# A change to a kernel

A Trainium2 kernel in raw Bass. Each change is traced through the code before it is run; then its result is given, and at the end why.

## The inputs

The reference program's inputs, by name, type and shape:

~~~text
x: float32 [128, 32, 256]
ctx_2048: float32 [128, 257, 256]
mask_Bx1xSxS_fk0: float32 [128, 1, 32, 32]
L0_xattn_q_w: float32 [256, 256]
L0_xattn_q_b: float32 [256]
L0_xattn_k_w: float32 [256, 256]
L0_xattn_k_b: float32 [256]
L0_xattn_v_w: float32 [256, 256]
L0_xattn_v_b: float32 [256]
L0_xattn_k_img_w: float32 [256, 256]
L0_xattn_k_img_b: float32 [256]
L0_xattn_v_img_w: float32 [256, 256]
L0_xattn_v_img_b: float32 [256]
L0_xattn_o_w: float32 [256, 256]
L0_xattn_o_b: float32 [256]
L0_xattn_norm_q_w: float32 [256]
L0_xattn_norm_k_w: float32 [256]
L0_xattn_norm_k_img_w: float32 [256]
L0_attn_wq: float32 [256, 256]
L0_attn_wk: float32 [256, 256]
L0_attn_wv: float32 [256, 256]
L0_attn_wout: float32 [256, 256]
L0_attn_lambda_q1: float32 [64]
L0_attn_lambda_q2: float32 [64]
L0_attn_lambda_k1: float32 [64]
L0_attn_lambda_k2: float32 [64]
L0_attn_subln_weight: float32 [128]
L0_ffn_weight1: bfloat16 [704, 256]
L0_ffn_weight2: bfloat16 [704, 256]
L0_ffn_weight3: bfloat16 [256, 704]
L1_xattn_Wq: float32 [256, 256]
L1_xattn_Wk: float32 [256, 256]
L1_xattn_Wv: float32 [256, 256]
L1_xattn_Wo: float32 [256, 256]
L1_xattn_gate: float32 [1, 32, 1, 1]
L1_attn_Wq: float32 [256, 256]
L1_attn_Wk: float32 [256, 256]
L1_attn_Wv: float32 [256, 256]
L1_attn_Wo: float32 [256, 256]
L1_ffn_Wg: float32 [8, 256, 256]
L1_ffn_Wu: float32 [8, 256, 256]
L1_ffn_Wd: float32 [8, 256, 256]
L1_ffn_Wr: float32 [256, 8]
L1_ffn_temperature: float32 [1]
~~~

## The kernel

This version passes the check below. Parts that the changes do not touch are left out, as marked.

~~~python
from contextlib import ExitStack
import numpy as np
import concourse.bass as bass
from concourse import mybir
P = 128
D = 256
L = 32
K = 257
B = 128
CHUNKS = B * L // P
EXPERTS = 8
F32 = mybir.dt.float32
# ... lines 13 to 16 left out
C_IDENT = 0
C_FOLD = C_IDENT + P
# ... lines 19 to 21 left out
C_CAUSAL = C_OWN + 4
C_LOWER = C_CAUSAL + L
# ... lines 24 to 30 stand in the diff
CONST_COLS = C_SIN1 + 2 * D
LAMBDA_INIT = 0.8 - 0.6 * float(np.exp(-0.3 * 12))
def rope_table():
    inv = 1.0 / 10000.0 ** (np.arange(0, 64, 2).astype(np.float64) / 64)
    ang = np.repeat(np.outer(np.arange(P) % L, inv), 2, axis=1)
    sign = np.tile([-1.0, 1.0], 32)
    return np.stack([np.tile(np.cos(ang), (1, 8)), np.tile(np.sin(ang) * sign, (1, 8))], 1).astype(np.float32)
# ... lines 38 to 40 left out
def constants():
    c = np.zeros((P, CONST_COLS), np.float32)
    p, f = np.arange(P), np.arange(D)
    c[:, C_IDENT:C_IDENT + P] = np.eye(P)
    c[:, C_FOLD:C_FOLD + L] = p[:, None] % L == np.arange(L)
    c[:, C_HEAD16:C_HEAD16 + 4] = (p[:, None] % 64) // 16 == np.arange(4)
# ... lines 47 to 54 stand in the diff
    sign = np.array([-1.0] * 4 + [1.0] * 4, np.float32)
    c[:, C_COS1:C_COS1 + 2 * D] = np.tile(np.cos(ang), (1, 64))
    c[:, C_SIN1:C_SIN1 + 2 * D] = np.tile(np.sin(ang) * sign, (1, 64))
    c[:, C_CAUSAL:C_CAUSAL + L] = np.where(np.arange(L) > (p % 2 * 16 + p % L // 2)[:, None], -1e30, 0.0)
# ... lines 59 to 62 left out
def ge(eng, sem, count):
    if not isinstance(count, int) or count > 0:
        eng.wait_ge(sem, count)
class At:
# ... lines 67 to 70 left out
    def b(self, d=0):
        return (self.o + d) % 4
    def chunk(self, d=0):
        return self.i + (self.o + d) // 4
    def live(self, d=0):
        return not isinstance(self.i, int) or 0 <= self.n(d) < B
    def live_chunk(self, d=0):
        return not isinstance(self.i, int) or 0 <= self.chunk() + d < CHUNKS
    def count(self, d, per=1, of=0):
        if isinstance(self.i, int):
            return max(min(self.n(d) + 1, B) * per - of, 0)
        return self.i * (4 * per) + ((self.o + d + 1) * per - of)
# ... lines 83 to 86 left out
    def chunks(self, d, per=1, of=0):
        if isinstance(self.i, int):
            return max(min(self.chunk() + d + 1, CHUNKS) * per - of, 0)
        return self.i * per + ((self.o // 4 + d + 1) * per - of)
# ... lines 91 to 103 left out
BLOCK = 64
SUPER = 32
WEIGHTS = FF * D
def code_steps():
# ... lines 108 to 110 left out
    return np.concatenate([np.tile(begin[turn], (P, 1)), np.tile(height[turn], (P, 1))], 1).astype(np.float32)
def image_attention(nc, io):
    x_in, x_out = io["x_in"], io["x_out"]
    HEAD = 16
    T = 4
    FIRST, TURNS = -4, CHUNKS - 2
    with ExitStack() as stack:
        def sb(name, shape, dt=F32):
            return stack.enter_context(nc.sbuf_tensor(f"{name}_i", shape, dt))
        def pb(name):
            return stack.enter_context(nc.psum_tensor(f"{name}_i", [P, 512], F32))
        def sem(name):
            return nc.alloc_semaphore(f"{name}_i")
        used_cols = C_LAST1
        const = sb("const", [P, used_cols])
        ident = const[:, C_IDENT:C_IDENT + P]
        pair = const[:, C_PAIR:C_PAIR + 2]
# ... lines 128 to 134 left out
        ones = sb("ones", [P, 1])
# ... lines 136 to 138 left out
        sq, sq_sum = sb("sq", [P, 2, 2 * P]), sb("sq_sum", [P, 2 * P])
        k_ms, k_inv = sb("k_ms", [P, 2]), sb("k_inv", [P, 2])
# ... lines 141 to 144 left out
        v_last_all, v_last_raw, v_last = sb("v_last_all", [P, D]), sb("v_last_raw", [P, D]), sb("v_last", [P, D])
        q_bd = [sb(f"q_bd{j}", [P, 2, 2, L]) for j in range(2)]
# ... lines 147 to 154 stand in the diff
        stats, mean_var, var_eps, inv_std = sb("stats", [P, 6]), sb("mean_var", [P, 2]), sb("var_eps", [P, 1]), sb("inv_std", [P, 1])
# ... lines 156 to 160 left out
        a_ps, b_ps, c_ps, out_ps = pb("a_ps"), pb("b_ps"), pb("c_ps"), pb("out_ps")
        out_heads = out_ps[:, 0:P].rearrange("p (f h q) -> p f h q", f=2, h=2)
        loaded, const_ready, last_stored = sem("loaded"), sem("const_ready"), sem("last_stored")
        waited, pool_waited = sem("waited"), sem("pool_waited")
        ctx_in = [sem(f"ctx_in{j}") for j in range(4)]
        x_tok_in, x_res_in, v_last_in, stored = sem("x_tok_in"), sem("x_res_in"), sem("v_last_in"), sem("stored")
        first_full, first_out, first_ss, first_ms, first_inv, first_row = (sem(f"first_{n}") for n in ("full", "out", "ss", "ms", "inv", "row"))
        k_full, k_raw_ready, sq_ready, sq_sum_ready = sem("k_full"), sem("k_raw_ready"), sem("sq_ready"), sem("sq_sum_ready")
        tail_full, k_ms_ready, k_inv_ready, row_full, k_ready = sem("tail_full"), sem("k_ms_ready"), sem("k_inv_ready"), sem("row_full"), sem("k_ready")
        v_full, v_ready = sem("v_full"), sem("v_ready")
        item_full = [sem(f"{n}_full") for n in ("y", "xn_t", "q", "q_t")]
        xn_t_ready, q_raw, q_ss_ready, q_ms_ready, q_inv_ready, qn_ready, q_t_ready, y_ready = (
# ... lines 173 to 182 stand in the diff
        nf_steps = sb("nf_steps", [S, 128])
# ... lines 184 to 201 left out
            return (None, xn_t_ready, q_raw, q_t_ready)[b], at.chunks(1)
# ... lines 203 to 209 stand in the diff
        def _(sp):
            def load_ctx(at, d):
                sp.dma_start(ctx_t[at.b(d)][:, :, :], io["ctx_t"][bass.ds(at.n(d), 1), :, :].rearrange("o (c p) k -> p (o c) k", p=P)).then_inc(ctx_in[at.b(d)], 16)
            sp.dma_start(x_tok[:, :], x_in[0:P, :]).then_inc(x_tok_in, 16)
            sp.dma_start(const[:, 0:used_cols], io["const"][:, 0:used_cols]).then_inc(loaded, 16)
# ... lines 215 to 219 left out
            sp.dma_start(q_b[:, :], io["q_b"].rearrange("(a n) -> a n", a=1).broadcast_to([P, D])).then_inc(loaded, 16)
            sp.dma_start(o_b[:, :], io["o_b"].rearrange("(a n) -> a n", a=1).broadcast_to([P, D])).then_inc(loaded, 16)
# ... lines 222 to 224 left out
                sp.dma_start(nf_w[:, n * SUPER:n * SUPER + SUPER, :], io[f"weight{n + 1}"].rearrange("(s k) b -> s k b", s=S)).then_inc(nf_loaded, 16)
# ... lines 226 to 232 stand in the diff
                    if at.live_chunk():
                        ge(sp, bias_added, at.chunks(-1))
                        sp.dma_start(x_res[:, :], x_in[bass.ds(at.chunk() * P, P), :]).then_inc(x_res_in, 16)
                if at.b() == 1:
                    if at.live_chunk(2):
                        ge(sp, xn_ready, at.chunks(1))
# ... lines 239 to 246 stand in the diff
                if at.b() == 0 and at.live_chunk(-1):
                    sp.wait_ge(y_ready, at.chunks(-1))
                    sp.dma_start(x_out[bass.ds((at.chunk() - 1) * P, P), :], y_tok[:, :]).then_inc(stored, 16)
# ... lines 250 to 256 left out
        def _(pe):
# ... lines 258 to 277 left out
            def slot(at):
                if at.live(2):
                    if at.live(-1):
                        pe.wait_ge(turn_read[0], at.count(-1))
                    else:
                        ge(pe, k_raw_ready, at.count(1))
# ... lines 284 to 290 stand in the diff
                    last.then_inc(row_full, 1)
# ... lines 292 to 319 left out
                if at.live():
# ... lines 321 to 326 left out
                    for i in range(T):
                        last = pe.transpose(c_ps[:, i * P:i * P + P], probs[:, i, P:2 * P], ident)
                    last.then_inc(turned[1], 1)
                if has_tail(at):
                    if has_item(at):
# ... lines 332 to 344 stand in the diff
                    last.then_inc(tail_full, 1)
# ... lines 346 to 354 left out
                if at.live():
                    ge(pe, out_read, at.count(-1))
                    pe.wait_ge(turn_read[0], at.count(0))
                    pe.wait_ge(turn_read[1], at.count(0))
# ... lines 359 to 372 stand in the diff
        def _(act):
# ... lines 374 to 397 left out
        def _(pool):
            pool.wait_ge(const_ready, 1)
            pool.wait_ge(first_ms, 1)
            pool.tensor_tensor(k_last_inv[:, :], k_last_ms[:, :], half[:, 0:1], ALU.pow).then_inc(first_inv, 1)
# ... lines 402 to 414 stand in the diff
                        pool.tensor_tensor(v_last[:, :], v_last_raw[:, :], last_rows, ALU.mult).then_inc(v_last_ready, 1)
                if at.live(2):
                    pool.wait_ge(sq_ready, at.count(2))
                    pool.tensor_tensor(sq_sum[:, :], sq[:, 0, :], sq[:, 1, :], ALU.add).then_inc(sq_sum_ready, 1)
# ... lines 419 to 429 left out
                if at.live(2):
                    pool.wait_ge(k_ms_ready, at.count(2))
                    pool.tensor_tensor(k_inv[:, :], k_ms[:, :], half[:, :], ALU.pow).then_inc(k_inv_ready, 1)
            every_slot(pool, FIRST, TURNS, slot)
# ... lines 434 to 441 stand in the diff
            dve.sem_inc(nf_step, 4 * NF_CODED[0])
            dve.wait_ge(loaded, 16 * N_LOADS)
            dve.scalar_tensor_tensor(out=qk_w[:, :], in0=cols[:, 4:6], scalar=float(HEAD) ** -0.5, in1=cols[:, 6:8], op0=ALU.mult, op1=ALU.mult).then_inc(dve_step, 1)
            dve.wait_ge(first_full, 1)
            dve.tensor_tensor(k_last_raw[:, :, :], a_ps[:, 0:2 * P].rearrange("p (f n) -> p f n", f=2), k_b.unsqueeze(2).broadcast_to([P, 2, B]), ALU.add).then_inc(dve_step, 1)
# ... lines 447 to 459 left out
            def nf4(at):
# ... lines 461 to 476 left out
                if g in NF_CODED if fixed else thirds[0] is not None:
                    third = (g - NF_CODED[0]) // 8 if fixed else thirds[0]
                    own = slice(third * SUPER, third * SUPER + SUPER)
# ... lines 480 to 524 left out
            def product(n):
                own = slice(n * SUPER, n * SUPER + SUPER)
                dve.tensor_tensor(nf_code[:, own, :], nf_code[:, own, :], nf_scaler[:, n, :].unsqueeze(2).broadcast_to([S, SUPER, BLOCK]), ALU.mult).then_inc(nf_done, 1)
            def slot(at):
# ... lines 529 to 578 left out
                if at.b() == 1:
                    nf4(at)
                if has_tail(at):
# ... lines 582 to 591 stand in the diff
                        dve.tensor_reduce(neg_max[:, i:i + 1], s_ps[i][:, 0:K], AX.X, ALU.max, negate=True).then_inc(max_ready, 1)
                if at.live():
                    b = at.b()
# ... lines 595 to 601 stand in the diff
                    for o in range(1, 5):
# ... lines 603 to 611 left out
def adapter_attention(nc, io):
    x_in, x_out = io["x_in"], io["x_out"]
    HEAD = 8
    T = 8
    N = K + L
    FIRST, TURNS = -6, CHUNKS - 3
    with ExitStack() as stack:
        def sb(name, shape, dt=F32):
            return stack.enter_context(nc.sbuf_tensor(f"{name}_a", shape, dt))
        def pb(name, shape=(P, 512)):
            return stack.enter_context(nc.psum_tensor(f"{name}_a", list(shape), F32))
        def sem(name):
            return nc.alloc_semaphore(f"{name}_a")
        const = sb("const", [P, CONST_COLS])
        ident = const[:, C_IDENT:C_IDENT + P]
        head_rows = const[:, C_HEAD8:C_HEAD8 + 4]
# ... lines 628 to 634 left out
        v_last_all, v_last_raw, v_last = sb("v_last_all", [P, D]), sb("v_last_raw", [P, D]), sb("v_last", [P, D])
        q_bd = [sb(f"q_bd{j}", [P, 2, 4, L]) for j in range(2)]
        neg_max, row_sum, inv_sum, gated = sb("neg_max", [P, T]), sb("row_sum", [P, T]), sb("inv_sum", [P, T]), sb("gated", [P, T])
# ... lines 638 to 645 stand in the diff
        self_t = sb("self_t", [P, 2, P])
        v_bd = [sb(f"v_bd{j}", [P, 2, P]) for j in range(2)]
        own = sb("own", [P, 2, 4, L])
        attn_t = sb("attn_t", [P, 2, P])
# ... lines 650 to 655 left out
        a_ps, b_ps, c_ps, out_ps = pb("a_ps"), pb("b_ps"), pb("c_ps"), pb("out_ps")
        loaded, const_ready, last_stored = sem("loaded"), sem("const_ready"), sem("last_stored")
        waited, pool_waited, sp_waited = sem("waited"), sem("pool_waited"), sem("sp_waited")
        ctx_in, mask_in = [sem(f"ctx_in{j}") for j in range(4)], [sem(f"mask_in{j}") for j in range(4)]
        x_tok_in, x_res_in, v_last_in, stored = sem("x_tok_in"), sem("x_res_in"), sem("v_last_in"), sem("stored")
# ... lines 661 to 663 left out
        y_full, qk_full, qk_t_full, v_self_full = (sem(f"{n}_full") for n in ("y", "qk", "qk_t", "v_self"))
# ... lines 665 to 671 stand in the diff
        out_done, out_read, attn_ready = sem("out_done"), sem("out_read"), sem("attn_ready")
        ln_step, inv_step, self_step, sum_step, rope_step = (sem(n) for n in ("ln_step", "inv_step", "self_step", "sum_step", "rope_step"))
# ... lines 674 to 676 left out
        def _(sp):
# ... lines 678 to 687 left out
            for h in range(4):
                sp.dma_start(gate[32 * h:32 * h + 32, :], io["gate"][h:h + 1, :].broadcast_to([32, T])).then_inc(loaded, 16)
            for n in range(4):
                load_ctx(At(0, n), 0)
                load_mask(At(0, n), 0)
# ... lines 693 to 705 stand in the diff
                if at.live(5) and at.live(1):
# ... lines 707 to 728 left out
        def _(pe):
# ... lines 730 to 761 left out
            def slot(at):
# ... lines 763 to 773 left out
                    last.then_inc(v_full, 1)
# ... lines 775 to 781 stand in the diff
                elif at.b() == 1 and at.live_chunk(1):
                    pe.wait_ge(xn_t_ready, at.chunks(1))
                    for c in range(2):
                        last = pe.matmul(b_ps[:, :], xn_t[:, c, :], w_qk[:, c, :], start=c == 0, stop=c == 1)
# ... lines 786 to 791 left out
                elif at.b() == 3:
# ... lines 793 to 796 left out
                    if at.live_chunk(2):
                        pe.wait_ge(xn_ready, at.chunks(2))
                        for c in range(2):
                            last = pe.transpose(b_ps[:, D + c * P:D + c * P + P], xn[:, c * P:c * P + P], ident)
                    if at.live_chunk(1) or at.live_chunk(2):
                        last.then_inc(v_self_full, 1)
                if at.live():
# ... lines 804 to 812 stand in the diff
                    wait_item(at)
                    turn(b_ps, 1, 1)
                if at.live(1):
                    pe.wait_ge(exp_done, at.count(1, T, 4))
# ... lines 817 to 823 stand in the diff
                    keys(c_ps, ctx_t[at.b(2)], 2 * P).then_inc(k_full, 1)
                if at.live(1):
# ... lines 826 to 834 left out
                        wait_item(at)
# ... lines 836 to 850 stand in the diff
                        for r in range(2):
                            turned_p = probs_t1[r] if f else probs_t0[at.b() % 2][r]
                            for g in range(4):
                                last = pe.matmul(out_ps[32 * g:32 * g + 32, f * P:f * P + P], v[at.b() % 2][:, r, f * P + 32 * g:f * P + 32 * g + 32],
# ... lines 855 to 858 left out
        def _(act):
# ... lines 860 to 869 left out
            def slot(at):
# ... lines 871 to 894 left out
                if at.live(1):
# ... lines 896 to 899 left out
                    copy_turn(at, 0, 1, b_ps)
            every_slot(act, FIRST, TURNS, slot)
# ... lines 902 to 912 stand in the diff
                    pool.wait_ge(inv_ready, at.count(0, 2))
                    pool.sem_inc(pool_waited, 1)
                    normalize(b, 1)
                    pool.wait_ge(self_inv_ready, at.count(0))
                    pool.tensor_tensor(self_p[:, :, :], self_e[:, :, :], self_inv[:, :].unsqueeze(2).broadcast_to([P, T, L]), ALU.mult).then_inc(self_p_ready, 1)
                    if b == 0:
                        ge(pool, out_done, at.count(-1))
                        pool.wait_ge(v_last_in, at.chunks(0, 64))
                        pool.tensor_tensor(v_last[:, :], v_last_raw[:, :], last_rows, ALU.mult).then_inc(v_last_ready, 1)
# ... lines 922 to 928 stand in the diff
                    pool.tensor_tensor(q_bd[b % 2][:, :, :, :], q_t[:, :, b * L:b * L + L].unsqueeze(2).broadcast_to([P, 2, 4, L]),
                                       head_rows.unsqueeze(1).unsqueeze(3).broadcast_to([P, 2, 4, L]), ALU.mult).then_inc(q_bd_ready, 1)
# ... lines 931 to 936 left out
        def _(dve):
# ... lines 938 to 946 stand in the diff
            dve.wait_ge(first_full, 2)
            dve.tensor_copy(v_last_all[:, :], b_ps[:, 0:D]).then_inc(first_out, 1)
            dve.wait_ge(first_out, 2)
            def maxima(at, f):
                dve.wait_ge(scores_done, at.count(1, T, 4 - 4 * f))
# ... lines 952 to 956 left out
            def weights(at, f):
                t = slice(4 * f, 4 * f + 4)
                dve.wait_ge(exp_done, at.count(1, T, 4 - 4 * f))
                dve.reciprocal(inv_sum[:, t], row_sum[:, t]).then_inc(inv_step, 1)
                dve.wait_ge(inv_step, at.count(1, 2, 1 - f))
                dve.tensor_tensor(gated[:, t], inv_sum[:, t], gate[:, t], ALU.mult).then_inc(inv_ready, 1)
            def select(at):
# ... lines 964 to 972 stand in the diff
# ... lines 973 to 986 left out
                if at.b() == 0 and at.live_chunk(-1):
# ... lines 988 to 990 left out
# ... lines 991 to 998 stand in the diff
# ... lines 999 to 1031 left out
class TurnRing:
# ... lines 1033 to 1040 left out
        at = self.items.index((stage, n))
# ... lines 1042 to 1051 left out
    def out(self, t, stage, n, back=0):
        own = self.of_stage[stage]
# ... lines 1054 to 1059 left out
        last = isinstance(t, int) and t == self.turns - 1 and stage not in self.ahead
# ... lines 1061 to 1067 left out
class Ring:
# ... lines 1069 to 1073 left out
        at = self.items.index((stage, n))
# ... lines 1075 to 1077 left out
    def out(self, i, stage, n, back=0):
        own = self.of_stage[stage]
        return i * len(own) + (own.index(n) + 1 + len(own) * (1 - back))
    def before(self, i, stage, n):
        at = self.items.index((stage, n)) - self.banks
        return self.items[at][0], self.out(i, *self.items[at], back=at < 0)
def differential_attention(nc, io):
# ... lines 1085 to 1090 left out
    with ExitStack() as stack:
        def sb(name, shape, dt=F32):
            return stack.enter_context(nc.sbuf_tensor(f"{name}_d", shape, dt))
        def lanes(name, shape):
            return [sb(f"{name}{a}", shape) for a in range(LANES)]
        def sem(name):
            return nc.alloc_semaphore(f"{name}_d")
        const = sb("const", [P, C_FOLD])
        rope = sb("rope", [P, 2, 2 * D])
        same = sb("same", [P, P])
        ident = const[:, C_IDENT:C_IDENT + P]
# ... lines 1102 to 1113 left out
        neg_max, row_sum, inv_sum = lanes("neg_max", [P, 4]), lanes("row_sum", [P, 4]), lanes("inv_sum", [P, 4])
        probs, diff, diff_t = lanes("probs", [P, 4, P]), lanes("diff", [P, 2, P]), lanes("diff_t", [P, 2, P])
        squares = sb("squares", [P, 2, P])
        ss, ms, inv_rms = lanes("ss", [P, 2]), lanes("ms", [P, 2]), lanes("inv_rms", [P, 2])
        attn, attn_t, y = lanes("attn", [P, 2, P]), lanes("attn_t", [P, 2, P]), lanes("y", [P, D])
        bank = [stack.enter_context(nc.psum_tensor(f"bank{n}_d", [P, 512], F32)) for n in range(8)]
        loaded, waited, const_ready, lam_ready, lam_done = sem("loaded"), sem("waited"), sem("const_ready"), sem("lam_ready"), sem("lam_done")
# ... lines 1121 to 1126 left out
        step, ln_step = sem("dve_step"), sem("ln_step")
# ... lines 1128 to 1323 left out
            def normalize(t):
                for a in range(LANES):
                    dve.wait_ge(x_in_sem[a], t * 16 + 16)
                    last = dve.bn_stats(stats[a][:, :], x_tok[a][:, :])
                last.then_inc(ln_step, 1)
                dve.wait_ge(ln_step, t * 2 + 1)
                dve.sem_inc(waited, 1)
                for a in range(LANES):
                    last = dve.bn_aggr(mean_var[a][:, :], stats[a][:, :])
                last.then_inc(ln_step, 1)
                dve.wait_ge(ln_step, t * 2 + 2)
                for a in range(LANES):
                    dve.tensor_scalar(var_eps[a][:, :], mean_var[a][:, 1:2], 1e-5, None, ALU.add).then_inc(ln_dve, 1)
                for a in range(LANES):
                    dve.wait_ge(ln_pool, n_of(t, a))
                    dve.tensor_scalar(xn[a][:, :], x_tok[a][:, :], mean_var[a][:, 0:1], inv_std[a][:, :], ALU.subtract, ALU.mult).then_inc(xn_ready, 1)
# ... lines 1340 to 1392 left out
def gated_feed_forward(nc, io):
# ... lines 1394 to 1398 left out
    with ExitStack() as stack:
        def sb(name, shape, dt=F32):
            return stack.enter_context(nc.sbuf_tensor(f"{name}_g", shape, dt))
        def lanes(name, shape):
            return [sb(f"{name}{a}", shape) for a in range(LANES)]
        def sem(name):
            return nc.alloc_semaphore(f"{name}_g")
        ident = sb("ident", [P, P])
# ... lines 1407 to 1419 left out
        loaded, waited, const_ready, w_turned, w_ready = sem("loaded"), sem("waited"), sem("const_ready"), sem("w_turned"), sem("w_ready")
# ... lines 1421 to 1543 left out
            def normalize(i):
                for a in range(LANES):
                    dve.wait_ge(x_in_sem[a], i * 16 + 16)
                    last = dve.bn_stats(stats[a][:, :], x_tok[a][:, :])
                last.then_inc(step, 1)
                dve.wait_ge(step, i * 2 + 1)
                dve.sem_inc(waited, 1)
                for a in range(LANES):
                    last = dve.bn_aggr(mean_var[a][:, :], stats[a][:, :])
                last.then_inc(step, 1)
                dve.wait_ge(step, i * 2 + 2)
                for a in range(LANES):
                    dve.tensor_scalar(var_eps[a][:, :], mean_var[a][:, 1:2], 1e-5, None, ALU.add).then_inc(ln_dve, 1)
                for a in range(LANES):
                    dve.wait_ge(ln_pool, i * LANES + (a + 1))
                    dve.tensor_scalar(xn[a][:, :], x_tok[a][:, :], mean_var[a][:, 0:1], inv_std[a][:, :], ALU.subtract, ALU.mult).then_inc(xn_ready, 1)
# ... lines 1560 to 1580 left out
    def live(self, d=0):
        return not isinstance(self.i, int) or 0 <= self.n(d) < self.turns
# ... lines 1583 to 1596 left out
        def sb(name, shape, dt=F32):
            return stack.enter_context(nc.sbuf_tensor(f"{name}_r", shape, dt))
        def sem(name):
            return nc.alloc_semaphore(f"{name}_r")
        const = sb("const", [P, C_LOWER])
        ident, causal = const[:, C_IDENT:C_IDENT + P], const[:, C_CAUSAL:C_CAUSAL + L]
# ... lines 1603 to 1610 left out
        scores, probs, probs_t = ([sb(f"{n}{a}", [P, HEADS * L]) for a in range(LANES)] for n in ("scores", "probs", "probs_t"))
        neg_max = [sb(f"neg_max{a}", [P, HEADS]) for a in range(LANES)]
        inv_sum = sb("inv_sum", [P, G, HEADS])
        attn, attn_t = sb("attn", [P, LANES, G, 4, HD]), sb("attn_t", [P, LANES, 2, P])
# ... lines 1615 to 1620 left out
        loaded, zeroed, const_ready = sem("loaded"), sem("zeroed"), sem("const_ready")
# ... lines 1622 to 1627 left out
        weighed_full, inv_ready, weighed_out, attn_ready, out_full, y_ready = (
            sem(n) for n in ("weighed_full", "inv_ready", "weighed_out", "attn_ready", "out_full", "y_ready"))
# ... lines 1630 to 1830 left out
            def normalize(t):
                if t.live(1):
                    dve.wait_ge(xt_full, t.done(1, 2))
                dve.wait_ge(ln_pool, t.done(2))
                for a in range(LANES):
                    dve.tensor_scalar(xn[:, a, :], x_tok[:, a, :], mean_var[:, a, 0:1], inv_std[:, a:a + 1], ALU.subtract, ALU.mult).then_inc(xn_ready, 1)
# ... lines 1837 to 1889 left out
def routed_experts(nc, io):
    N, E, TILES = LANES * P, EXPERTS, D // P
# ... lines 1892 to 1897 left out
    with ExitStack() as stack:
        def sb(name, shape, dt=F32):
            return stack.enter_context(nc.sbuf_tensor(f"{name}_e", shape, dt))
        def lanes(name, shape):
            return [sb(f"{name}{a}", shape) for a in range(LANES)]
        def sem(name):
            return nc.alloc_semaphore(f"{name}_e")
        ident, lower = sb("ident", [P, P]), sb("lower", [P, E * E])
# ... lines 1906 to 1917 left out
        loaded, waited, const_ready = sem("loaded"), sem("waited"), sem("const_ready")
# ... lines 1919 to 1923 left out
        ln_dve, ln_pool, xn_ready, step, ln_step = sem("ln_dve"), sem("ln_pool"), sem("xn_ready"), sem("dve_step"), sem("ln_step")
# ... lines 1925 to 2024 left out
        def _(dve):
# ... lines 2026 to 2037 left out
            def normalize(i):
                for a in range(LANES):
                    dve.wait_ge(x_in_sem[a], i * 16 + 16)
                    last = dve.bn_stats(stats[a][:, :], x_tok[a][:, :])
                last.then_inc(ln_step, 1)
                dve.wait_ge(ln_step, i * 2 + 1)
                dve.sem_inc(waited, 1)
                for a in range(LANES):
                    last = dve.bn_aggr(mean_var[a][:, :], stats[a][:, :])
                last.then_inc(ln_step, 1)
                dve.wait_ge(ln_step, i * 2 + 2)
                for a in range(LANES):
                    dve.tensor_scalar(var_eps[a][:, :], mean_var[a][:, 1:2], 1e-5, None, ALU.add).then_inc(ln_dve, 1)
                for a in range(LANES):
                    dve.wait_ge(ln_pool, i * LANES + (a + 1))
                    dve.tensor_scalar(xn[a][:, :], x_tok[a][:, :], mean_var[a][:, 0:1], inv_std[a][:, :], ALU.subtract, ALU.mult).then_inc(xn_ready, 1)
# ... lines 2054 to 2129 left out
def six_layers(nc, io):
    def buffer(name, shape, dt=F32):
        return nc.dram_tensor(name, shape, dt, kind="Internal").ap()
    x = [io["x"], *(buffer(f"x_after_{n}", (B * L, D)) for n in range(5)), io["out"]]
    turned = {f"w{n}": buffer(f"nf4_w{n}", (WEIGHTS // BLOCK, BLOCK), BF16) for n in (1, 2, 3)}
    scratch = {"scratch_v": buffer("scratch_v", (B * L, D)), **{f"scratch_{s}": buffer(f"scratch_{s}", (CHUNKS // LANES, 2, P, LANES * P)) for s in "qk"}}
    def layer(prefix, n, **more):
        own = {name[len(prefix):]: ap for name, ap in io.items() if name.startswith(prefix)}
        return {"const": io["const"], "ctx_t": io["ctx_t"], "ctx_last": io["ctx_last"], "x_in": x[n], "x_out": x[n + 1], **own, **more}
    def phase(build, *args):
        with nc.cleanup_on_exit():
# ... lines 2141 to 2150 stand in the diff
    import concourse.bacc as bacc
    from concourse.bass_utils import run_bass_kernel_spmd
    given = {name: np.asarray(a) for name, a in inputs.items()}
# ... lines 2154 to 2171 left out
    io = {name[3:]: nc.dram_tensor(name, a.shape, mybir.dt.from_np(a.dtype), kind="ExternalInput").ap() for name, a in arrays.items()}
    io["out"] = nc.dram_tensor("out", (B * L, D), F32, kind="ExternalOutput").ap()
# ... lines 2174 to 2176 left out
~~~

## The check

Each version is built for the chip and then run in the instruction-level simulator with its race detector on. The run must end, and the outputs must be finite and agree with the reference within bounds. A version can fail by a data race, a semaphore race, a deadlock, NaN or inf, wrong values, a read of memory that it has not written, or a refusal by the build. The simulator fills memory that was never written with NaN and refuses most reads of bytes that still belong to an earlier tile.

## Change 1, to the kernel above

~~~diff
--- before.py
+++ after.py
@@ -24,7 +24,9 @@
 C_ROWS16 = C_LOWER + EXPERTS ** 2
 C_ROWS8 = C_ROWS16 + 8
 C_PAIR = C_ROWS8 + 16
-C_LAST0 = C_PAIR + 2
+C_BATCH16 = C_PAIR + 2
+C_BATCH8 = C_BATCH16 + 4
+C_LAST0 = C_BATCH8 + 4
 C_LAST1 = C_LAST0 + D
 C_COS1 = C_LAST1 + D
 C_SIN1 = C_COS1 + 2 * D
@@ -47,8 +49,10 @@
     c[:, C_HEAD8:C_HEAD8 + 4] = (p[:, None] % 32) // 8 == np.arange(4)
     c[:, C_OWN:C_OWN + 4] = p[:, None] // 32 == np.arange(4)
     c[:, C_PAIR:C_PAIR + 2] = (p[:, None] % 32) // 16 == np.arange(2)
-    c[:, C_LAST0:C_LAST0 + D] = p[:, None] % 32 == f // 32 % 4
-    c[:, C_LAST1:C_LAST1 + D] = p[:, None] % 32 == f // 32
+    c[:, C_BATCH16:C_BATCH16 + 4] = p[:, None] % 32 // 4 == np.arange(4)
+    c[:, C_BATCH8:C_BATCH8 + 4] = p[:, None] % 32 // 8 == np.arange(4)
+    c[:, C_LAST0:C_LAST0 + D] = (p[:, None] % 32 < 16) & (p[:, None] // 64 * 8 + p[:, None] % 4 * 2 + p[:, None] // 32 % 2 == f // 16)
+    c[:, C_LAST1:C_LAST1 + D] = p[:, None] % 8 * 4 + p[:, None] // 32 == f // 8
     inv = 1.0 / 10000.0 ** (np.arange(0, 8, 2, dtype=np.float32) / 8)
     ang = np.outer(np.arange(L, dtype=np.float32), inv)
     ang = np.concatenate([ang, ang], -1)[p % L]
@@ -147,8 +151,8 @@
         neg_max, row_sum, inv_sum = sb("neg_max", [P, T]), sb("row_sum", [P, T]), sb("inv_sum", [P, T])
         probs = sb("probs", [P, T, K])
         probs_t = [sb(f"probs_t{r}", [P, 4 * P]) for r in range(2)]
-        p_last = [sb(f"p_last{b}", [P, P]) for b in range(4)]
-        p_last_t = sb("p_last_t", [P, P])
+        batch_rows = const[:, C_BATCH16:C_BATCH16 + 4]
+        p_last, p_last_t, p_rows = sb("p_last", [P, L]), sb("p_last_t", [P, L]), sb("p_rows", [P, 4, L])
         own = sb("own", [P, 2, L])
         attn_t = sb("attn_t", [P, 2, P])
         x_tok, x_res, res_bias, y_tok = (sb(n, [P, D]) for n in ("x_tok", "x_res", "res_bias", "y_tok"))
@@ -173,10 +177,10 @@
             sem(n) for n in ("xn_t_ready", "q_raw", "q_ss_ready", "q_ms_ready", "q_inv_ready", "qn_ready", "q_t_ready", "y_ready"))
         bias_added, ln_dve, ln_pool, xn_ready, v_last_ready = sem("bias_added"), sem("ln_dve"), sem("ln_pool"), sem("xn_ready"), sem("v_last_ready")
         q_bd_ready, scores_done, max_ready, exp_done, inv_ready = sem("q_bd_ready"), sem("scores_done"), sem("max_ready"), sem("exp_done"), sem("inv_ready")
-        probs_ready, p_last_ready, p_last_t_ready = sem("probs_ready"), sem("p_last_ready"), sem("p_last_t_ready")
+        probs_ready, p_last_ready, p_last_t_ready, p_rows_ready = sem("probs_ready"), sem("p_last_ready"), sem("p_last_t_ready"), sem("p_rows_ready")
         turned, turn_read = [sem("turned0"), sem("turned1")], [sem("turn_read0"), sem("turn_read1")]
         out_done, out_read = sem("out_done"), sem("out_read")
-        dve_step, ln_step, own_step = sem("dve_step"), sem("ln_step"), sem("own_step")
+        dve_step, ln_step, own_step, attn_step = sem("dve_step"), sem("ln_step"), sem("own_step"), sem("attn_step")
         S = WEIGHTS // (BLOCK * SUPER)
         PIECE = 4
         nf_w, nf_code = sb("nf_w", [S, 3 * SUPER, BLOCK], BF16), sb("nf_code", [S, 3 * SUPER, BLOCK], BF16)
@@ -203,7 +207,7 @@
         def has_item(at):
             return at.live_chunk(-1) if at.b() == 0 else at.live_chunk(1)
         def has_tail(at):
-            return at.live(0) or at.live(2)
+            return at.live(2)
         def tails(at):
             return at.n(3)
         @block.sync
@@ -226,7 +230,7 @@
             sp.dma_start(nf_steps[:, :], io["steps"][0:S, :]).then_inc(nf_loaded, 16)
             sp.sem_inc(stored, 16)
             sp.wait_ge(first_out, 1)
-            sp.dma_start(io["v_last"], v_last_all[:, :]).then_inc(last_stored, 16)
+            sp.dma_start(io["v_last"].rearrange("(b t) d -> b t d", t=T), v_last_all[:, :].unsqueeze(1).broadcast_to([P, T, D])).then_inc(last_stored, 16)
             sp.wait_ge(last_stored, 16)
             def slot(at):
                 if at.b() == 0:
@@ -239,8 +243,8 @@
                         sp.dma_start(x_tok[:, :], x_in[bass.ds((at.chunk() + 2) * P, P), :]).then_inc(x_tok_in, 16)
                     if at.live_chunk(1):
                         ge(sp, v_last_ready, at.chunks(0))
-                        for b in range(4):
-                            sp.dma_start(v_last_raw[32 * b:32 * b + 32, :], io["v_last"][bass.ds((at.chunk() + 1) * 4 + b, 1), :].broadcast_to([32, D])).then_inc(v_last_in, 16)
+                        for g in range(4):
+                            sp.dma_start(v_last_raw[32 * g:32 * g + 4 * T, :], io["v_last"][bass.ds((at.chunk() + 1) * (4 * T), 4 * T), :]).then_inc(v_last_in, 16)
                 if at.live(5) and at.live(1):
                     sp.wait_ge(v_full, at.count(1))
                     load_ctx(at, 5)
@@ -284,7 +288,6 @@
                     pe.wait_ge(ctx_in[at.b(2)], at.chunk(2) * 16 + 16)
                     keys(a_ps, ctx_t[at.b(2)], 2 * P).then_inc(k_full, 1)
                 if at.live(1):
-                    ge(pe, p_last_t_ready, at.count(-1))
                     pe.wait_ge(k_inv_ready, at.count(1))
                     for r in range(2):
                         last = pe.matmul(b_ps[:, r * P:r * P + P], k_inv[:, r:r + 1].broadcast_to([P, P]), ident, start=True, stop=True)
@@ -332,13 +335,9 @@
                         pe.wait_ge(*item_out(at))
                     elif at.live(1):
                         pe.wait_ge(k_ready, at.count(1))
-                    if at.live():
-                        pe.wait_ge(p_last_ready, at.count(0))
-                        last = pe.transpose(b_ps[:, 0:P], p_last[at.b()][:, :], ident)
-                    if at.live(2):
-                        pe.wait_ge(sq_sum_ready, at.count(2))
-                        for r in range(2):
-                            last = pe.matmul(b_ps[:, P + r:P + r + 1], sq_sum[:, r * P:r * P + P], ones[:, :], start=True, stop=True)
+                    pe.wait_ge(sq_sum_ready, at.count(2))
+                    for r in range(2):
+                        last = pe.matmul(b_ps[:, P + r:P + r + 1], sq_sum[:, r * P:r * P + P], ones[:, :], start=True, stop=True)
                     if isinstance(at.i, int) and at.n() == NF_SUM:
                         pe.wait_ge(nf_total_ready, 1)
                         last = pe.matmul(b_ps[0:S, D:D + 3], nf_ones[:, :], nf_total[:, :], start=True, stop=True)
@@ -359,14 +358,14 @@
                     for r in range(2):
                         for f in range(2):
                             for g in range(4):
-                                pe.matmul(out_ps[32 * g:32 * g + 32, f * 64:f * 64 + 64], v[at.b() % 2][:, r, f * P + 32 * g:f * P + 32 * g + 32],
-                                          probs_t[r][:, g * P + f * 64:g * P + f * 64 + 64], start=r == 0 and f == 0, stop=False, skip_group_check=True)
-                    pe.wait_ge(v_last_ready, at.chunks(0))
-                    pe.wait_ge(p_last_t_ready, at.count(0))
-                    for f in range(2):
-                        for g in range(4):
-                            last = pe.matmul(out_ps[32 * g:32 * g + 32, f * 64:f * 64 + 64], v_last[:, f * P + 32 * g:f * P + 32 * g + 32],
-                                             p_last_t[:, f * 64:f * 64 + 64], start=False, stop=True, skip_group_check=True)
+                                last = pe.matmul(out_ps[32 * g:32 * g + 32, f * 64:f * 64 + 64], v[at.b() % 2][:, r, f * P + 32 * g:f * P + 32 * g + 32],
+                                                 probs_t[r][:, g * P + f * 64:g * P + f * 64 + 64], start=r == 0 and f == 0, stop=r == 1, skip_group_check=True)
+                    if at.b() == 3:
+                        pe.wait_ge(v_last_ready, at.chunks(0))
+                        pe.wait_ge(p_rows_ready, at.chunks(0))
+                        for f in range(2):
+                            last = pe.matmul(out_ps[:, (2 + f) * P:(3 + f) * P], v_last[:, f * P:f * P + P], p_rows[:, :, :].rearrange("p b q -> p (b q)"),
+                                             start=False, stop=True, skip_group_check=True)
                     last.then_inc(out_done, 1)
             every_slot(pe, FIRST, TURNS, slot)
         @block.scalar
@@ -402,13 +401,16 @@
             pool.wait_ge(loaded, 16 * N_LOADS)
             def slot(at):
                 if at.live():
+                    b = at.b()
                     for i in range(T):
+                        if i == T - 1:
+                            if b == 0:
+                                ge(pool, p_last_t_ready, at.chunks(-1))
+                            pool.tensor_tensor(p_last[:, T * b:T * b + T], probs[:, :, 2 * P], inv_sum[:, :], ALU.mult).then_inc(p_last_ready, 1)
                         if i % 2 == 0:
                             pool.wait_ge(inv_ready, at.count(0, 2, 1 - i // 2))
                             pool.sem_inc(pool_waited, 1)
                         pool.tensor_scalar(probs[:, i, 0:2 * P], probs[:, i, 0:2 * P], inv_sum[:, i:i + 1], 1.0, ALU.mult, ALU.mult).then_inc(probs_ready, 1)
-                    b = at.b()
-                    pool.tensor_tensor(p_last[b][:, 32 * b:32 * b + T], probs[:, :, 2 * P], inv_sum[:, :], ALU.mult).then_inc(p_last_ready, 1)
                     if b == 0:
                         ge(pool, out_done, at.count(-1))
                         pool.wait_ge(v_last_in, at.chunks(0, 64))
@@ -434,8 +436,8 @@
         @block.vector
         def _(dve):
             dve.memset(half[:, :], -0.5)
-            for b in range(4):
-                dve.memset(p_last[b][:, :], 0.0)
+            dve.memset(p_last[:, :], 0.0)
+            dve.memset(v_last_raw[:, :], 0.0)
             dve.memset(nf_ones[:, :], 1.0)
             dve.memset(ones[:, :], 1.0).then_inc(const_ready, 1)
             dve.memset(nf_code[:, :, :], 0.0)
@@ -582,10 +584,13 @@
                     dve.wait_ge(tail_full, tails(at))
                     if isinstance(at.i, int) and at.n() == NF_SUM:
                         dve.tensor_scalar(nf_mean[:, :], b_ps[0:S, D:D + 3], 1.0 / (WEIGHTS // BLOCK), None, ALU.mult).then_inc(nf_link, 1)
-                    if at.live(2):
-                        last = dve.tensor_scalar(k_ms[:, :], b_ps[:, P:P + 2], 1.0 / D, 1e-6, ALU.mult, ALU.add).then_inc(k_ms_ready, 1)
-                    if at.live():
-                        dve.tensor_copy(p_last_t[:, :], b_ps[:, 0:P]).then_inc(p_last_t_ready, 1)
+                    dve.tensor_scalar(k_ms[:, :], b_ps[:, P:P + 2], 1.0 / D, 1e-6, ALU.mult, ALU.add).then_inc(k_ms_ready, 1)
+                if at.b() == 3 and at.live():
+                    dve.wait_ge(p_last_ready, at.count(0))
+                    dve.transpose(p_last_t[:, :], p_last[:, :]).then_inc(p_last_t_ready, 1)
+                    dve.wait_ge(p_last_t_ready, at.chunks(0))
+                    ge(dve, out_done, at.count(-4))
+                    dve.tensor_tensor(p_rows[:, :, :], p_last_t[:, :].unsqueeze(1).broadcast_to([P, 4, L]), batch_rows.unsqueeze(2).broadcast_to([P, 4, L]), ALU.mult).then_inc(p_rows_ready, 1)
                 if at.live(1):
                     for i in range(T):
                         dve.wait_ge(scores_done, at.count(1, T, T - 1 - i))
@@ -595,7 +600,10 @@
                     dve.wait_ge(out_done, at.count(0))
                     dve.tensor_scalar(own[:, :, :], out_heads[:, :, 0, :], pair[:, 0:1], None, ALU.mult).then_inc(own_step, 1)
                     dve.wait_ge(own_step, at.count(0))
-                    dve.scalar_tensor_tensor(out=attn_t[:, :, b * L:b * L + L], in0=out_heads[:, :, 1, :], scalar=pair[:, 1:2], in1=own[:, :, :], op0=ALU.mult, op1=ALU.add).then_inc(out_read, 1)
+                    dve.scalar_tensor_tensor(out=attn_t[:, :, b * L:b * L + L], in0=out_heads[:, :, 1, :], scalar=pair[:, 1:2], in1=own[:, :, :], op0=ALU.mult, op1=ALU.add).then_inc(attn_step if b == 3 else out_read, 1)
+                    if b == 3:
+                        dve.wait_ge(attn_step, at.chunks(0))
+                        dve.tensor_tensor(attn_t[:, :, :], attn_t[:, :, :], out_ps[:, 2 * P:4 * P].rearrange("p (f n) -> p f n", f=2), ALU.add).then_inc(out_read, 1)
             def groups(first, last, scaled, third):
                 scales[0], thirds[0] = scaled, third
                 with dve.Fori(first, last) as i:
@@ -638,8 +646,8 @@
         probs = sb("probs", [P, T, K])
         probs_t0 = [[sb(f"probs_t0{j}{r}", [P, 4 * P]) for r in range(2)] for j in range(2)]
         probs_t1 = [sb(f"probs_t1{r}", [P, 4 * P]) for r in range(2)]
-        p_last = [sb(f"p_last{b}", [P, P]) for b in range(4)]
-        p_last_t = sb("p_last_t", [P, P])
+        batch_rows = const[:, C_BATCH8:C_BATCH8 + 4]
+        p_last, p_last_t, p_rows = sb("p_last", [P, L]), sb("p_last_t", [P, L]), sb("p_rows", [P, 4, L])
         mask = [sb(f"mask{b}", [P, L]) for b in range(4)]
         self_s, self_e, self_p = sb("self_s", [P, T, L]), sb("self_e", [P, T, L]), sb("self_p", [P, T, L])
         self_max, self_sum, self_inv = sb("self_max", [P, T]), sb("self_sum", [P, T]), sb("self_inv", [P, T])
@@ -665,7 +673,8 @@
         y_ready, xn_t_ready, qk_read, qk_ready, qk_t_ready, v_self_ready = (sem(n) for n in ("y_ready", "xn_t_ready", "qk_read", "qk_ready", "qk_t_ready", "v_self_ready"))
         ln_dve, ln_pool, xn_ready, v_last_ready = sem("ln_dve"), sem("ln_pool"), sem("xn_ready"), sem("v_last_ready")
         q_bd_ready, scores_done, max_ready, exp_done, inv_ready = (sem(n) for n in ("q_bd_ready", "scores_done", "max_ready", "exp_done", "inv_ready"))
-        probs_ready, p_last_ready, p_last_t_ready = sem("probs_ready"), sem("p_last_ready"), sem("p_last_t_ready")
+        probs_ready, p_last_ready, p_last_t_ready, p_rows_ready = sem("probs_ready"), sem("p_last_ready"), sem("p_last_t_ready"), sem("p_rows_ready")
+        self_t_ready, own_step = sem("self_t_ready"), sem("own_step")
         self_added, self_ready, self_exp, self_inv_ready, self_p_ready, self_full = (sem(f"self_{n}") for n in ("added", "ready", "exp", "inv_ready", "p_ready", "full"))
         turned = [[sem(f"turned{f}{r}") for r in range(2)] for f in range(2)]
         turn_read = [[sem(f"turn_read{f}{r}") for r in range(2)] for f in range(2)]
@@ -693,13 +702,13 @@
             sp.sem_inc(stored, 16)
             sp.wait_ge(const_ready, 2)
             sp.wait_ge(first_out, 2)
-            sp.dma_start(io["v_last"], v_last_all[:, :]).then_inc(last_stored, 16)
+            sp.dma_start(io["v_last"].rearrange("(b t) d -> b t d", t=T), v_last_all[:, :].unsqueeze(1).broadcast_to([P, T, D])).then_inc(last_stored, 16)
             sp.wait_ge(last_stored, 16)
             def slot(at):
                 if at.b() == 1 and at.live_chunk(1):
                     ge(sp, v_last_ready, at.chunks(0))
-                    for b in range(4):
-                        sp.dma_start(v_last_raw[32 * b:32 * b + 32, :], io["v_last"][bass.ds((at.chunk() + 1) * 4 + b, 1), :].broadcast_to([32, D])).then_inc(v_last_in, 16)
+                    for g in range(4):
+                        sp.dma_start(v_last_raw[32 * g:32 * g + 4 * T, :], io["v_last"][bass.ds((at.chunk() + 1) * (4 * T), 4 * T), :]).then_inc(v_last_in, 16)
                 if at.b() == 3 and at.live_chunk(3):
                     sp.wait_ge(xn_ready, at.chunks(2))
                     sp.dma_start(x_tok[:, :], x_in[bass.ds((at.chunk() + 3) * P, P), :]).then_inc(x_tok_in, 16)
@@ -775,7 +784,7 @@
                 if at.live():
                     pe.wait_ge(turn_read[0][1], at.count(0))
                 if at.b() == 0 and at.live_chunk(-1):
-                    pe.wait_ge(attn_ready, at.count(-1))
+                    pe.wait_ge(out_read, at.count(-1))
                     for f in range(2):
                         last = pe.matmul(b_ps[:, 0:D], attn_t[:, f, :], w_o[:, f, :], start=f == 0, stop=f == 1)
                     last.then_inc(y_full, 1)
@@ -804,9 +813,8 @@
                     pe.wait_ge(k_ready, at.count(1))
                     pe.wait_ge(self_p_ready, at.count(0))
                     for f in range(2):
-                        pe.transpose(c_ps[:, f * P:f * P + P], self_p[:, 4 * f:4 * f + 4, :].rearrange("p g k -> p (g k)"), ident)
-                    pe.wait_ge(p_last_ready, at.count(0, 2))
-                    pe.transpose(c_ps[:, 2 * P:3 * P], p_last[at.b()][:, :], ident).then_inc(self_full, 1)
+                        last = pe.transpose(c_ps[:, f * P:f * P + P], self_p[:, 4 * f:4 * f + 4, :].rearrange("p g k -> p (g k)"), ident)
+                    last.then_inc(self_full, 1)
                     pe.wait_ge(v_ready, at.count(1))
                     pe.wait_ge(probs_ready, at.count(0, T))
                     turn(a_ps, 1, 0)
@@ -817,7 +825,7 @@
                     scores(at, 1)
                 if at.live(2):
                     if at.live():
-                        pe.wait_ge(p_last_t_ready, at.count(0))
+                        pe.wait_ge(self_t_ready, at.count(0))
                     else:
                         ge(pe, k_ready, at.count(1))
                     pe.wait_ge(ctx_in[at.b(2)], at.chunk(2) * 16 + 16)
@@ -836,15 +844,16 @@
                     turn(b_ps, 0, 1)
                 if at.live():
                     ge(pe, out_read, at.count(-1))
-                    pe.wait_ge(p_last_t_ready, at.count(0))
+                    pe.wait_ge(self_t_ready, at.count(0))
                     pe.wait_ge(v_bd_in[at.b() % 2], at.halves(0, 64))
                     for f in range(2):
                         pe.matmul(out_ps[:, f * P:f * P + P], v_bd[at.b() % 2][:, f, :], self_t[:, f, :], start=f == 0, stop=False, skip_group_check=True)
-                    pe.wait_ge(v_last_ready, at.chunks(0))
-                    for f in range(2):
-                        for g in range(4):
-                            pe.matmul(out_ps[32 * g:32 * g + 32, f * P:f * P + P], v_last[:, f * P + 32 * g:f * P + 32 * g + 32],
-                                      p_last_t[:, :], start=False, stop=False, skip_group_check=True)
+                    if at.b() == 3:
+                        pe.wait_ge(v_last_ready, at.chunks(0))
+                        pe.wait_ge(p_rows_ready, at.chunks(0))
+                        for f in range(2):
+                            pe.matmul(out_ps[:, (2 + f) * P:(3 + f) * P], v_last[:, f * P:f * P + P], p_rows[:, :, :].rearrange("p b q -> p (b q)"),
+                                      start=False, stop=True, skip_group_check=True)
                     pe.wait_ge(turn_read[1][0], at.count(0))
                     pe.wait_ge(turn_read[1][1], at.count(0))
                     for f in range(2):
@@ -902,11 +911,15 @@
         @block.gpsimd
         def _(pool):
             pool.wait_ge(const_ready, 2)
-            def normalize(b, f):
+            def normalize(b, f, turned_before=0):
                 last_cols = slice(4 * f, 4 * f + 4)
-                pool.tensor_tensor(p_last[b][:, 32 * b + 4 * f:32 * b + 4 * f + 4], probs[:, last_cols, 2 * P], gated[:, last_cols], ALU.mult).then_inc(p_last_ready, 1)
+                if b or f:
+                    pool.tensor_tensor(p_last[:, T * b + 4 * f:T * b + 4 * f + 4], probs[:, last_cols, 2 * P], gated[:, last_cols], ALU.mult).then_inc(p_last_ready, 1)
                 for t in range(4 * f, 4 * f + 4):
                     pool.tensor_scalar(probs[:, t, 0:2 * P], probs[:, t, 0:2 * P], gated[:, t:t + 1], 1.0, ALU.mult, ALU.mult).then_inc(probs_ready, 1)
+                if not (b or f):
+                    ge(pool, p_last_t_ready, turned_before)
+                    pool.tensor_tensor(p_last[:, 0:4], probs[:, last_cols, 2 * P], gated[:, last_cols], ALU.mult).then_inc(p_last_ready, 1)
             def slot(at):
                 if at.live():
                     b = at.b()
@@ -922,7 +935,7 @@
                 if at.live(1):
                     pool.wait_ge(inv_ready, at.count(1, 2, 1))
                     pool.sem_inc(pool_waited, 1)
-                    normalize(at.b(1), 0)
+                    normalize(at.b(1), 0, at.chunks(0) if at.live_chunk() else 0)
                 if at.live(2):
                     b = at.b(2)
                     pool.wait_ge(qk_t_ready, at.chunks(1) if at.b() >= 2 else at.chunks(0))
@@ -938,9 +951,7 @@
             dve.memset(half[:, :], -0.5)
             for j in range(2):
                 dve.memset(v_bd[j][:, :, :], 0.0)
-            for b in range(3):
-                dve.memset(p_last[b][:, :], 0.0)
-            dve.memset(p_last[3][:, :], 0.0).then_inc(const_ready, 1)
+            dve.memset(p_last[:, :], 0.0).then_inc(const_ready, 1)
             dve.wait_ge(const_ready, 2)
             dve.wait_ge(first_full, 1)
             dve.tensor_copy(k_last[:, :, :], a_ps[:, 0:2 * P].rearrange("p (f n) -> p f n", f=2)).then_inc(first_out, 1)
@@ -964,9 +975,15 @@
                 b = at.b(-1)
                 dve.wait_ge(out_done, at.count(-1))
                 dve.tensor_tensor(own[:, :, :, :], out_ps[:, 0:2 * P].rearrange("p (f h q) -> p f h q", f=2, h=4),
-                                  head_rows.unsqueeze(1).unsqueeze(3).broadcast_to([P, 2, 4, L]), ALU.mult).then_inc(out_read, 1)
-                dve.wait_ge(out_read, at.count(-1))
+                                  head_rows.unsqueeze(1).unsqueeze(3).broadcast_to([P, 2, 4, L]), ALU.mult).then_inc(own_step if b == 3 else out_read, 1)
+                if b == 3:
+                    dve.wait_ge(own_step, at.chunks(-1))
+                else:
+                    dve.wait_ge(out_read, at.count(-1))
                 dve.tensor_reduce(attn_t[:, :, b * L:b * L + L], own[:, :, :, :].rearrange("p f h q -> p f q h"), AX.X, ALU.add).then_inc(attn_ready, 1)
+                if b == 3:
+                    dve.wait_ge(attn_ready, at.count(-1))
+                    dve.tensor_tensor(attn_t[:, :, :], attn_t[:, :, :], out_ps[:, 2 * P:4 * P].rearrange("p (f n) -> p f n", f=2), ALU.add).then_inc(out_read, 1)
             def slot(at):
                 if at.live(-1) and at.b() == 0:
                     select(at)
@@ -991,8 +1008,13 @@
                     dve.tensor_tensor(y_tok[:, :], b_ps[:, 0:D], x_res[:, :], ALU.add).then_inc(y_ready, 1)
                 if at.live():
                     dve.wait_ge(self_full, at.count(0))
-                    dve.tensor_copy(self_t[:, :, :], c_ps[:, 0:2 * P].rearrange("p (f n) -> p f n", f=2))
-                    dve.tensor_copy(p_last_t[:, :], c_ps[:, 2 * P:3 * P]).then_inc(p_last_t_ready, 1)
+                    dve.tensor_copy(self_t[:, :, :], c_ps[:, 0:2 * P].rearrange("p (f n) -> p f n", f=2)).then_inc(self_t_ready, 1)
+                if at.live() and at.b() == 3:
+                    dve.wait_ge(p_last_ready, at.count(0, 2))
+                    dve.transpose(p_last_t[:, :], p_last[:, :]).then_inc(p_last_t_ready, 1)
+                    dve.wait_ge(p_last_t_ready, at.chunks(0))
+                    ge(dve, out_done, at.count(-4))
+                    dve.tensor_tensor(p_rows[:, :, :], p_last_t[:, :].unsqueeze(1).broadcast_to([P, 4, L]), batch_rows.unsqueeze(2).broadcast_to([P, 4, L]), ALU.mult).then_inc(p_rows_ready, 1)
                 if at.b() == 1 and at.live_chunk(1):
                     cos = const[:, C_COS1:C_COS1 + 2 * D]
                     sin = const[:, C_SIN1:C_SIN1 + 2 * D].rearrange("p (h s d) -> p h s d", s=2, d=4)
@@ -2141,10 +2163,10 @@
             build(nc, *args)
             nc.all_engine_barrier()
     nf4 = {f"weight{n}": io[f"L0_ffn_weight{n}"] for n in (1, 2, 3)}
-    phase(image_attention, layer("L0_xattn_", 0, v_last=buffer("v_last_0", (B, D)), **nf4, **turned))
+    phase(image_attention, layer("L0_xattn_", 0, v_last=buffer("v_last_0", (B * 4, D)), **nf4, **turned))
     phase(differential_attention, layer("L0_attn_", 1))
     phase(gated_feed_forward, layer("L0_ffn_", 2, **turned))
-    phase(adapter_attention, layer("L1_xattn_", 3, v_last=buffer("v_last_1", (B, D))))
+    phase(adapter_attention, layer("L1_xattn_", 3, v_last=buffer("v_last_1", (B * 8, D))))
     phase(reshaped_attention, layer("L1_attn_", 4, **scratch))
     phase(routed_experts, layer("L1_ffn_", 5))
 def kernel(**inputs):
~~~

### Trace

1. Hunks in order.
 - Constants: `C_BATCH16` and `C_BATCH8` added before `C_LAST0`; both `C_LAST` masks redefined.
 - Image buffers: `p_last` becomes [P,32], with `p_last_t` [P,32] and `p_rows` [P,4,32]; new semaphores `p_rows_ready`, `attn_step`; `has_tail` narrowed to `live(2)`.
 - Image SP: each v_last row is stored T times, and 4T rows are loaded per 32-partition group.
 - Image PE: a `p_last_t_ready` wait and the `p_last` transpose into `b_ps` go; at b==3 a matmul fills `out_ps` columns 256:512.
 - Image Pool: `p_last` is written before the last scaling. DVE gains memsets, a transpose, a `p_rows` product and a final add.
 - Adapter: the same scheme, with `self_t_ready`, `own_step`, and the y matmul waiting on `out_read`.
 - Driver: v_last buffers grow to B*4 and B*8 rows.

2. Image indices. `p_last[:, T*b:T*b+T]` covers columns 0..15 over b=0..3. Score rows are (f,h,q), so partition block 32k has f=k//2, h=k%2. A block transpose gives `p_last_t[32k+j, q]`, j=4b+i. `C_BATCH16` selects p%32//4==b, nothing for j≥16. The head is 8f+2i+h, and `C_LAST0` tests p//64*8 + p%4*2 + p//32%2 == f//16. They agree. Output column (b,q) matches `attn_t[:, f, b*L+q]`.

3. Adapter indices. j=8b+t fills 32 columns, with rows (h,q). The head is 4t+h; `C_LAST1` tests p%8*4 + p//32. Agreed. `C_BATCH8` is p%32//8.

4. Row supply. The store writes rows 4b..4b+3 (or 8b..8b+7) with batch b's row, each destination named once. Chunk c loads rows 16c..16c+15, so row j belongs to batch j//4. Four DMAs give 64 increments, matching `at.chunks(0, 64)`. The load follows `last_stored` at 16.

5. Are partitions 16..31 of each image group unwritten when Pool reads all of `v_last_raw`? `dve.memset(v_last_raw...)` stands before the memset that increments `const_ready`, and Pool waits on that. SP's first load is behind `first_out` and `last_stored`; the `first_out` incrementer in this phase is left out, but in the adapter it is a DVE copy behind the memsets. The adapter loads 32 rows per group, so nothing is missing.

6. Does `start=False` into columns 256:512 add stale data? The Trainium skill's PSUM page says a starting matmul clears the bits of the whole bank in the quadrants it writes. In the image the r=0, f=0 matmuls start in all four quadrants before the new ones. In the adapter the f=0 self matmul covers 128 rows. The new columns therefore overwrite, once per f. Later probability matmuls without start leave their own partial sums' bits intact.

7. Image `b_ps` after the lost wait. In slot n the row matmul now waits only `k_inv_ready` count(1), item n+1. That item's tail was in slot n-1; Pool waited `k_ms_ready`, and DVE raised it on its read of `b_ps[:, P:P+2]`, with `nf_mean` issued earlier. The tail itself waited `item_out`. Last slots: 125 still has a tail (item 127), 126 makes the row, 126 and 127 have none. `tails(at)` = n+3: slot -2 gives 1, slot 125 gives 128, one per tail.

8. Image Pool. At i=3 both `inv_ready` waits (2n+1, 2n+2) have passed, so all four `inv_sum` columns exist. The `p_last` read precedes the last `probs_ready`, so turns that wait for all four also follow the read of `probs[:, :, 256]`. At b==0 of chunk c the wait is `p_last_t_ready` ≥ c; chunk 0 waits for nothing. DVE transposes chunk c-1 in the preceding slot, so there is no cycle. Item 3's transpose waits `p_last_ready` ≥ 4.

9. `p_rows` reuse: `out_done` count(-4) at item 7 is 4, meaning item 3's matmuls ended. The PE waits `p_rows_ready` ≥ 2 there. `v_last` is rewritten at b==0 after `out_done` count(-1), hence after the sole b==3 reader.

10. Image result. For item 3, `attn_step` reaches 1 and chunks(0)=1 before the add. `out_read` is raised by the add only, so it counts one per item: 1,2,3,4. The PE's next `out_ps` write waits count(-1), so the bank is not written during the add. The add has one PSUM and one SBUF input, which is legal.

11. Adapter select. In slot 4, b=3: `own_step` ≥ 1, the reduce raises `attn_ready` to 4, then the add raises `out_read` to 4. The PE's y matmul waits `out_read` ≥ 4, which covers the completed `attn_t`. For b<3 `out_read` is still raised once on `own`. Final chunk: slot 128 waits 128, with 128 increments.

12. Adapter Pool puts item b=0, f=0 after its `probs_ready` increments. Can ACT's next f=0 exp overwrite `probs[:, 0:4, 256]`, or DVE `gated[:, 0:4]`, before that read? Take slot 3: Pool reads for item 4, then in the same slot makes `q_bd` for item 5. Item 5's scores need that `q_bd_ready`, its exp needs the scores, and `weights` waits `exp_done`. Both overwrites follow the read. The exact waits before `scores` are left out, but the product cannot be used without them.

13. Does that Pool wait close a cycle? In slot 3 it needs `p_last_t_ready` ≥ 1. DVE needs `p_last_ready` ≥ 8, the eighth being item 3 f=1, which Pool issued earlier in slot 3. DVE also needs `self_full` for item 3, whose `self_p_ready` precedes too. Slot -1 passes 0. No cycle shows.

14. Adapter `c_ps` and `self_t`: the copy raises `self_t_ready` once per item; keys and the self matmul wait it. The next `self_t` write waits `self_full` of a later item, behind the old out matmul on the PE queue, whose matmuls complete in order. Engine rules: DVE transposes 32×32 blocks in SBUF, and [P,32] is four such. Its use in fp32 is the one point that the Trainium skill does not say.

15. Weighing. No data, ordering or count fault was met. The riskiest new access is the adapter's late `p_last` read of `probs` and `gated`, closed by the following `q_bd_ready` increment that item 5's scores require. Remaining doubt lies in left-out waits and the fp32 transpose. The forecast is a pass.

Verdict before the run: it passes the check (chance of passing: 82 in 100).

### Result

The version passed the check. It also gave the right result on a Trainium2 chip.

## Why change 1 passed

A near version failed with a data race:

~~~text
RaceCondition: Single-core race (core 0)
WRITE(probs_i) without proper synchronization with prior op READ(probs_i) which is Pool instruction #1025, but this WRITE is only synchronized with Pool instructions through #1024.
Prior Instruction I-1502 :  PL TensorTensor out=[dt.float32@p_last_i_set+8:[[32, 128], [1, 4]]] in=[dt.float32@probs_i_set+256:[[1028, 128], [257, 4]], dt.float32@inv_sum_i_set:[[4, 128], [1, 4]]] op=AluOpType.mult  update:S[p_last_ready_i]++1
[cut]
~~~

From that version to this one:

~~~diff
--- before.py
+++ after.py
@@ -402,13 +402,14 @@
             def slot(at):
                 if at.live():
+                    b = at.b()
                     for i in range(T):
+                        if i == T - 1:
+                            if b == 0:
+                                ge(pool, p_last_t_ready, at.chunks(-1))
+                            pool.tensor_tensor(p_last[:, T * b:T * b + T], probs[:, :, 2 * P], inv_sum[:, :], ALU.mult).then_inc(p_last_ready, 1)
                         if i % 2 == 0:
                             pool.wait_ge(inv_ready, at.count(0, 2, 1 - i // 2))
                             pool.sem_inc(pool_waited, 1)
                         pool.tensor_scalar(probs[:, i, 0:2 * P], probs[:, i, 0:2 * P], inv_sum[:, i:i + 1], 1.0, ALU.mult, ALU.mult).then_inc(probs_ready, 1)
-                    b = at.b()
-                    if b == 0:
-                        ge(pool, p_last_t_ready, at.chunks(-1))
-                    pool.tensor_tensor(p_last[:, T * b:T * b + T], probs[:, :, 2 * P], inv_sum[:, :], ALU.mult).then_inc(p_last_ready, 1)
                     if b == 0:
                         ge(pool, out_done, at.count(-1))
~~~

The easiest place to break was image Pool's read of `probs[:, :, 2 * P]`. The old kernel also issued this product after all four scalings. There PE waited `p_last_ready` before `pe.transpose(b_ps[:, 0:P], p_last[at.b()][:, :], ident)`, and its last `out_ps` matmuls waited `p_last_t_ready`. That per-item wait likely ordered the next write of `probs`. The change drops it, leaving `probs_ready` as the likely signal in slot 126, which has no tail.

The near version kept the product after the loop. Its message names the read: `p_last_i_set+8` is T*b = 8, so b=2, with `probs_i_set+256`. It is Pool #1025, while the write is ordered only through #1024, which is the fourth scaling in the printed order. The writer is not named; likely it is the next item's exp on ScalarE.

This version issues the product under `if i == T - 1:`, before the fourth `tensor_scalar(...).then_inc(probs_ready, 1)`. A writer ordered behind that increment is also behind the product. The rule for the race comes from the message. That the earlier Pool read is finished rests on the GPSIMD page: each core finishes its share of one instruction before starting the next, and both cover the same partitions. The adapter likewise reads before `probs_ready`, except at b=0, f=0, where the later `q_bd_ready` serves.

The trace in hindsight. Step 8 decided it: "The `p_last` read precedes the last `probs_ready`", the order the near version lacked. The recount agrees on `inv_ready` 2n+1 and 2n+2, tails 1 to 128, `out_done` count(-4) = 4 at item 7, and `p_last_ready` 8 in adapter slot 3. Step 8 rests on left-out image `turn` and exp lines, and the message supports that chain for #1024. Step 12 leans on left-out waits before `scores`, and step 5 on a left-out image `first_out` increment; the simulator pass found no race there. Step 14's doubt about the fp32 `dve.transpose` is settled by the right result on the chip.

To carry over. When a change removes a per-item wait on a Pool result, check whether that wait also protected the buffer Pool read, and whether the read is issued before the Pool increment that the next writer is still ordered behind.
